# Shorter dependent chains on the Vector engine for the artanh scale and layer-norm statistics, with one Scalar-engine block moved earlier in its slot

A Trainium2 kernel in raw Bass, reviewed for correctness before it was run.

## The reference

~~~python
import numpy as np
import jax
import jax.numpy as jnp
def _softmax(x, axis=-1):
    return jax.nn.softmax(x, axis=axis)
def _gelu(x):
    return jax.nn.gelu(x, approximate=True)
def _silu(x):
    return jax.nn.silu(x)
def _sigmoid(x):
    return jax.nn.sigmoid(x)
def _layernorm(x, axis=-1, eps=1e-05):
    m = jnp.mean(x, axis=axis, keepdims=True)
    v = jnp.var(x, axis=axis, keepdims=True)
    return (x - m) / jnp.sqrt(v + eps)
def _scatter_add(tgt, idx, src, axis=0):
    return tgt.at[idx].add(src)
def _segment_sum(src, seg, n):
    return jax.ops.segment_sum(src, seg, n)
kernel_name = 'mk_adj_resnorm_d4_adj_r2_585aa7'
def setup_inputs(seed: int=0):
    np.random.seed(seed)
    _w = jnp.asarray
    def _rec_inputs():
        import jax
        import jax.numpy as jnp
        _gk = jax.random.key(seed)
        x = -1.56e-05 + 0.05755 * jax.random.normal(jax.random.fold_in(_gk, 1), (128, 128, 128), jnp.float32)
        _a = jax.random.bernoulli(jax.random.fold_in(_gk, 2), 0.125, (128, 128, 128))
        _a = jnp.logical_or(_a, jnp.eye(128, dtype=bool))
        _af = _a.astype(jnp.float32)
        _af = _af * jax.random.uniform(jax.random.fold_in(_gk, 3), (128, 128, 128), jnp.float32, 0.05, 0.00012207)
        adj = _af
        _nm = jnp.ones((128, 128), dtype=bool)
        nodemask = jnp.where(_nm, 1.0, 0.0).astype(jnp.float32)
        return (x, adj, nodemask)
    x, adj, nodemask = _rec_inputs()
    def _L0_gnn_setup():
        import jax, jax.numpy as jnp
        import numpy as np
        C = 1.0
        SQRT_C = jnp.float32(np.sqrt(C))
        MIN_NORM = 1e-15
        BALL_EPS = 0.004
        def _norm(x):
            return jnp.clip(jnp.linalg.norm(x, axis=-1, keepdims=True), MIN_NORM, None)
        def _artanh(x):
            return jnp.arctanh(jnp.clip(x, -1 + 1e-07, 1 - 1e-07))
        def logmap0(x):
            n = _norm(x)
            return _artanh(SQRT_C * n) * x / (SQRT_C * n)
        def expmap0(u):
            n = _norm(u)
            return jnp.tanh(SQRT_C * n) * u / (SQRT_C * n)
        def project(x):
            n = _norm(x)
            maxnorm = (1.0 - BALL_EPS) / SQRT_C
            return jnp.where(n > maxnorm, x * (maxnorm / n), x)
        key = jax.random.key(seed)
        k1, k2 = jax.random.split(key)
        B, N, D = (2, 4096, 128)
        x = project(expmap0(0.1 * jax.random.normal(k1, (B, N, D), dtype=jnp.float32)))
        adj = jax.random.uniform(k2, (B, N, N), dtype=jnp.float32) / N
        return {'x': x, 'adj': adj}
    _L0_gnn_all = _L0_gnn_setup()
    _L0_gnn_in = {k: v for k, v in _L0_gnn_all.items() if k in ()}
    del _L0_gnn_all
    def _L1_gnn_setup():
        import jax, jax.numpy as jnp
        import numpy as np
        B, N, D, C, L = (64, 256, 128, 128, 5)
        EDGE_P = 0.02
        def _gru_cell(m, h, w_ih, w_hh, b_ih, b_hh):
            gi = m @ w_ih.T + b_ih
            gh = h @ w_hh.T + b_hh
            i_r, i_z, i_n = jnp.split(gi, 3, axis=-1)
            h_r, h_z, h_n = jnp.split(gh, 3, axis=-1)
            r = jax.nn.sigmoid(i_r + h_r)
            z = jax.nn.sigmoid(i_z + h_z)
            n = jnp.tanh(i_n + r * h_n)
            return (1.0 - z) * n + z * h
        key = jax.random.key(seed)
        ks = jax.random.split(key, 8)
        x = jax.random.normal(ks[0], (B, N, D), dtype=jnp.float32)
        adj = (jax.random.uniform(ks[1], (B, N, N)) < EDGE_P).astype(jnp.float32)
        mask = jnp.ones((B, N), dtype=jnp.float32)
        s = 1.0 / np.sqrt(C).astype(np.float32)
        weight = jax.random.uniform(ks[2], (L, C, C), minval=-s, maxval=s, dtype=jnp.float32)
        w_ih = jax.random.uniform(ks[3], (3 * C, C), minval=-s, maxval=s, dtype=jnp.float32)
        w_hh = jax.random.uniform(ks[4], (3 * C, C), minval=-s, maxval=s, dtype=jnp.float32)
        b_ih = jax.random.uniform(ks[5], (3 * C,), minval=-s, maxval=s, dtype=jnp.float32)
        b_hh = jax.random.uniform(ks[6], (3 * C,), minval=-s, maxval=s, dtype=jnp.float32)
        return dict(x=x, adj=adj, mask=mask, weight=weight, w_ih=w_ih, w_hh=w_hh, b_ih=b_ih, b_hh=b_hh)
    _L1_gnn_all = _L1_gnn_setup()
    _L1_gnn_in = {k: v for k, v in _L1_gnn_all.items() if k in ('weight', 'w_ih', 'w_hh', 'b_ih', 'b_hh')}
    del _L1_gnn_all
    def _L2_gnn_setup():
        import jax, jax.numpy as jnp
        import numpy as np
        key = jax.random.key(seed)
        k1, k2, k3, k4 = jax.random.split(key, 4)
        B, N, d_in, d_out = (8, 1024, 128, 128)
        x = jax.random.normal(k1, (B, N, d_in), dtype=jnp.float32)
        adj_hat = jax.random.uniform(k2, (B, N, N), dtype=jnp.float32)
        W = jax.random.normal(k3, (d_out, d_in), dtype=jnp.float32) * (1.0 / np.sqrt(d_in))
        b = jax.random.normal(k4, (d_out,), dtype=jnp.float32) * 0.01
        return {'x': x, 'adj_hat': adj_hat, 'W': W, 'b': b}
    _L2_gnn_all = _L2_gnn_setup()
    _L2_gnn_in = {k: v for k, v in _L2_gnn_all.items() if k in ('W', 'b')}
    del _L2_gnn_all
    def _L3_gnn_setup():
        import jax, jax.numpy as jnp
        import numpy as np
        B, K, H = (32, 512, 128)
        LN_EPS = 1e-05
        def layer_norm(x, gamma, beta):
            mu = jnp.mean(x, axis=-1, keepdims=True)
            var = jnp.mean(jnp.square(x - mu), axis=-1, keepdims=True)
            return (x - mu) * jax.lax.rsqrt(var + LN_EPS) * gamma + beta
        key = jax.random.key(seed)
        k1, k2, k3, k4 = jax.random.split(key, 4)
        x = jax.random.normal(k1, (B, K, H), dtype=jnp.float32)
        adj = jax.random.uniform(k2, (B, K, K), dtype=jnp.float32)
        s = 1.0 / np.sqrt(H)
        W_rel = jax.random.normal(k3, (H, H), dtype=jnp.float32) * s
        b_rel = jnp.zeros((H,), dtype=jnp.float32)
        W_root = jax.random.normal(k4, (H, H), dtype=jnp.float32) * s
        ln_gamma = jnp.ones((H,), dtype=jnp.float32)
        ln_beta = jnp.zeros((H,), dtype=jnp.float32)
        return {'x': x, 'adj': adj, 'W_rel': W_rel, 'b_rel': b_rel, 'W_root': W_root, 'ln_gamma': ln_gamma, 'ln_beta': ln_beta}
    _L3_gnn_all = _L3_gnn_setup()
    _L3_gnn_in = {k: v for k, v in _L3_gnn_all.items() if k in ('W_rel', 'b_rel', 'W_root', 'ln_gamma', 'ln_beta')}
    del _L3_gnn_all
    return {'x': x, 'adj': adj, 'nodemask': nodemask, 'L1_gnn_weight': _L1_gnn_in['weight'], 'L1_gnn_w_ih': _L1_gnn_in['w_ih'], 'L1_gnn_w_hh': _L1_gnn_in['w_hh'], 'L1_gnn_b_ih': _L1_gnn_in['b_ih'], 'L1_gnn_b_hh': _L1_gnn_in['b_hh'], 'L2_gnn_W': _L2_gnn_in['W'], 'L2_gnn_b': _L2_gnn_in['b'], 'L3_gnn_W_rel': _L3_gnn_in['W_rel'], 'L3_gnn_b_rel': _L3_gnn_in['b_rel'], 'L3_gnn_W_root': _L3_gnn_in['W_root'], 'L3_gnn_ln_gamma': _L3_gnn_in['ln_gamma'], 'L3_gnn_ln_beta': _L3_gnn_in['ln_beta']}
def reference(x, adj, nodemask, L1_gnn_weight, L1_gnn_w_ih, L1_gnn_w_hh, L1_gnn_b_ih, L1_gnn_b_hh, L2_gnn_W, L2_gnn_b, L3_gnn_W_rel, L3_gnn_b_rel, L3_gnn_W_root, L3_gnn_ln_gamma, L3_gnn_ln_beta):
    import jax
    import jax.numpy as jnp
    def _L0_gnn_ref(x, adj):
        import jax, jax.numpy as jnp
        import numpy as np
        C = 1.0
        SQRT_C = jnp.float32(np.sqrt(C))
        MIN_NORM = 1e-15
        BALL_EPS = 0.004
        def _norm(x):
            return jnp.clip(jnp.linalg.norm(x, axis=-1, keepdims=True), MIN_NORM, None)
        def _artanh(x):
            return jnp.arctanh(jnp.clip(x, -1 + 1e-07, 1 - 1e-07))
        def logmap0(x):
            n = _norm(x)
            return _artanh(SQRT_C * n) * x / (SQRT_C * n)
        def expmap0(u):
            n = _norm(u)
            return jnp.tanh(SQRT_C * n) * u / (SQRT_C * n)
        def project(x):
            n = _norm(x)
            maxnorm = (1.0 - BALL_EPS) / SQRT_C
            return jnp.where(n > maxnorm, x * (maxnorm / n), x)
        x_tangent = logmap0(x)
        support_t = jnp.einsum('bij,bjd->bid', adj, x_tangent)
        return project(expmap0(support_t))
    def _L1_gnn_ref(x, adj, mask, weight, w_ih, w_hh, b_ih, b_hh):
        import jax, jax.numpy as jnp
        import numpy as np
        B, N, D, C, L = (64, 256, 128, 128, 5)
        EDGE_P = 0.02
        def _gru_cell(m, h, w_ih, w_hh, b_ih, b_hh):
            gi = m @ w_ih.T + b_ih
            gh = h @ w_hh.T + b_hh
            i_r, i_z, i_n = jnp.split(gi, 3, axis=-1)
            h_r, h_z, h_n = jnp.split(gh, 3, axis=-1)
            r = jax.nn.sigmoid(i_r + h_r)
            z = jax.nn.sigmoid(i_z + h_z)
            n = jnp.tanh(i_n + r * h_n)
            return (1.0 - z) * n + z * h
        A = (adj != 0).astype(x.dtype)
        h = x
        for l in range(weight.shape[0]):
            m = jnp.einsum('bnd,de->bne', h, weight[l])
            agg = jnp.einsum('bij,bid->bjd', A, m)
            h = _gru_cell(agg, h, w_ih, w_hh, b_ih, b_hh)
        return h * mask[..., None]
    def _L2_gnn_ref(x, adj_hat, W, b):
        import jax, jax.numpy as jnp
        import numpy as np
        N = adj_hat.shape[1]
        diag = jnp.diagonal(adj_hat, axis1=-2, axis2=-1)
        d = adj_hat.sum(axis=-1) - diag
        d_inv_sqrt = jnp.power(d, -0.5)
        dad = d_inv_sqrt[:, :, None] * adj_hat * d_inv_sqrt[:, None, :]
        h = jnp.einsum('bnd,od->bno', x, W) + b
        return jnp.einsum('bnm,bmo->bno', dad, h)
    def _L3_gnn_ref(x, adj, W_rel, b_rel, W_root, ln_gamma, ln_beta):
        import jax, jax.numpy as jnp
        import numpy as np
        B, K, H = (32, 512, 128)
        LN_EPS = 1e-05
        def layer_norm(x, gamma, beta):
            mu = jnp.mean(x, axis=-1, keepdims=True)
            var = jnp.mean(jnp.square(x - mu), axis=-1, keepdims=True)
            return (x - mu) * jax.lax.rsqrt(var + LN_EPS) * gamma + beta
        h = layer_norm(x, ln_gamma, ln_beta)
        agg = jnp.einsum('bij,bjh->bih', adj, h)
        conv = jnp.einsum('bkh,ho->bko', agg, W_rel) + b_rel + jnp.einsum('bkh,ho->bko', h, W_root)
        return x + jax.nn.relu(conv)
    x = _layernorm(x + _L0_gnn_ref(x, adj), axis=-1)
    x = _layernorm(x + _L1_gnn_ref(x, adj, nodemask, L1_gnn_weight, L1_gnn_w_ih, L1_gnn_w_hh, L1_gnn_b_ih, L1_gnn_b_hh), axis=-1)
    x = _layernorm(x + _L2_gnn_ref(x, adj, L2_gnn_W, L2_gnn_b), axis=-1)
    x = _layernorm(x + _L3_gnn_ref(x, adj, L3_gnn_W_rel, L3_gnn_b_rel, L3_gnn_W_root, L3_gnn_ln_gamma, L3_gnn_ln_beta), axis=-1)
    return x
_drawn_inputs = setup_inputs
def setup_inputs(seed=0):
    import zlib
    import numpy as np
    out = dict(_drawn_inputs(seed))
    spreads = {'L3_gnn_b_rel': (0.0, 0.275), 'L3_gnn_ln_gamma': (1.0, 0.2), 'L3_gnn_ln_beta': (0.0, 0.1)}
    factors = {'L2_gnn_b': 5.985}
    for name, (base, spread) in spreads.items():
        noise = np.random.default_rng([zlib.crc32(name.encode()), seed]).standard_normal(out[name].shape)
        drawn = base * np.exp(spread * noise) if base else spread * noise
        out[name] = jnp.asarray(drawn.astype(out[name].dtype))
    for name, factor in factors.items():
        out[name] = (out[name] * factor).astype(out[name].dtype)
    return out
~~~

## The kernel before

This version passed the check below.

Parts that the change does not touch are left out, as marked.

~~~python
from contextlib import ExitStack
import concourse.bass as bass
from concourse import mybir
F32 = mybir.dt.float32
F16 = mybir.dt.float16
I32 = mybir.dt.int32
ALU = mybir.AluOpType
ACT = mybir.ActivationFunctionType
AX = mybir.AxisListType
P = 128
C = 4
G = 4
W = C * P
BG = G * C
EPS = 1e-5
TINY_SQ = 1e-30
ATANH_MAX = 1.0 - 1e-7
BALL_MAX = 1.0 - 0.004
SERIES_BELOW = 0.25
SCALE_EXP = 8
PRE_IN, PRE_ART, PRE_XT, PRE_MM, PRE_BALL, PRE_V, PRE_LN, PRE_X1, PRE_X1T = 0, 4, 6, 7, 11, 12, 15, 16, 18
PRE_DINV = 11
POST_V2, POST_LN2, POST_X2, POST_X2T, POST_H, POST_Y = 0, 4, 5, 6, 6, 8
POST_LN3, POST_X3, POST_H3, POST_AGG, POST_CONV, POST_LN4, POST_OUT = 12, 13, 14, 15, 17, 21, 23
ART_STEPS = 20
BALL_STEPS = 2
LN_STEPS = 8
LN3_STEPS = 11
def build(nc, x, adj, nodemask, weight, w_ih, w_hh, b_ih, b_hh, w2, b2, w_rel, b_rel, w_root, gamma, beta, out):
    NB = x.shape[0] // BG
    L = weight.shape[0]
    S = L * G
    SN = S - G
    LOOP0, LOOP1 = 2, NB - 2
    with ExitStack() as ctx:
        def sb(name, shape, dt=F32):
            return ctx.enter_context(nc.sbuf_tensor(name, shape, dt))
        def pb(name, dt=F32):
            return ctx.enter_context(nc.psum_tensor(name, [P, 2048 // mybir.dt.size(dt)], dt))
        def sem(name):
            return ctx.enter_context(nc.semaphore(name))
        def sems(name, n):
            return [sem(f"{name}{i}") for i in range(n)]
        ident = sb("ident", [P, P])
        ident16 = sb("ident16", [P, P], F16)
        offdiag = sb("offdiag", [P, P])
        half16 = sb("half16", [P, 2, BG])
        w_hh_n = sb("w_hh_n", [P, 3, P])
        v_hi = sb("v_hi", [P, L, 3, P], F16)
# ... lines 50 to 73 left out
        x_tan = sb("x_tan", [P, 2, C, P])
        v1 = sb("v1", [P, G, C, P])
        x1_pre = sb("x1_pre", [P, G, C, P])
        act_junk = sb("act_junk", [P, C, P], F16)
# ... lines 78 to 136 left out
        names = """sumsq_done adj_off_done degree_done adjT_ps adjT_ready art_step art_ln_done dinv_pre_done dinv_mid_done
# ... lines 138 to 141 left out
            hT_ps v2_done st2_done ln2_step x2_ready x2T_ps x2T_ready h2_ps h2b_done h2s_ready y_ps v3_done st3_done
            ln3_step x3_ready h3g_done h3_ready h3T_ps agg3_ps h3T_ready agg3_ready conv_ps conv_done v4_done
            st4_done ln4_step out_ready
            art_norm art_max ball_max ball_norm ball_tanh ln1_pow ln2_pow ln3_pow ln4_pow ln1_ready ln2_ready ln3_ready ln3_factor ln4_ready""".split()
        (sumsq_done, adj_off_done, degree_done, adjT_ps, adjT_ready, art_step, art_ln_done, dinv_pre_done, dinv_mid_done,
         dinv_post_done, x_tan_ready, sup_ps, sup_ready, sup_sq_done, ball_step, v1_done, st1_done, ln1_step, x1_ready,
         n_first_hi, n_first_lo, x1T_ps, h_first_ready, hh_first_ready, hl_first_ready, linked_ready,
         agg_ps, agg_hi_ready, agg_lo_ready, gates_ps, r_ready, t_done, t2_done, cand_ready, z_ready, d_ready,
         zd_done, h_done, hh_ready, hl_ready, nt_ps, n_ready,
         hT_ps, v2_done, st2_done, ln2_step, x2_ready, x2T_ps, x2T_ready, h2_ps, h2b_done, h2s_ready, y_ps, v3_done,
         st3_done, ln3_step, x3_ready, h3g_done, h3_ready, h3T_ps, agg3_ps, h3T_ready, agg3_ready, conv_ps, conv_done,
         v4_done, st4_done, ln4_step, out_ready,
         art_norm, art_max, ball_max, ball_norm, ball_tanh, ln1_pow, ln2_pow, ln3_pow, ln4_pow, ln1_ready, ln2_ready, ln3_ready, ln3_factor, ln4_ready) = (sem(n) for n in names)
        def ge(eng, s, value):
            if not isinstance(value, int) or value > 0:
                eng.wait_ge(s, value)
        def live(batch):
            return not isinstance(batch, int) or 0 <= batch < NB
        def due(b, t, first, ahead):
            for g in range(G):
                if (first + g) % S == t:
                    batch = b + ahead - (first + g) // S
                    if live(batch):
                        yield batch, g
        def due_batch(b, t, first, ahead):
            batch = b + ahead - first // S
            return [batch] if first % S == t and live(batch) else []
        def earlier(b, t, back):
            batch, slot = (b, t - back) if t >= back else (b - 1, t - back + S)
            return [(batch, slot)] if live(batch) else []
        def following(b, t):
            batch, slot = (b, t + 1) if t < S - 1 else (b + 1, 0)
            return [(batch, slot)] if live(batch) else []
        def run(eng, slot):
            for b in range(-1, LOOP0):
                for t in range(S):
                    slot(b, t)
            with eng.Fori(LOOP0, LOOP1) as b:
                for t in range(S):
                    slot(b, t)
            for b in range(LOOP1, NB + 2):
                for t in range(S):
                    slot(b, t)
        def graphs(row):
            return row[:, :].unsqueeze(1).broadcast_to([P, C, P])
        def columns(small, g):
            return small[:, C * g:C * g + C].unsqueeze(2).broadcast_to([P, C, P])
        def col(small, g, c):
            return small[:, C * g + c:C * g + c + 1]
        RSTD, SHIFT, VAR, NEG_MEAN = 6, 7, 5, 3
        def ln_dve(dve, st, ln, step, steps, batch, st_done, eps=EPS):
            me, mo, qe, qo = st[:, :, 1], st[:, :, 4], st[:, :, 2], st[:, :, 5]
            ge(dve, st_done, G * batch + G)
            dve.tensor_tensor(ln[:, 0], me, mo, ALU.add).then_inc(step, 1)
            dve.tensor_tensor(ln[:, 1], me, mo, ALU.subtract).then_inc(step, 1)
            dve.tensor_tensor(ln[:, 2], qe, qo, ALU.add).then_inc(step, 1)
            ge(dve, step, steps * batch + 2)
            dve.tensor_tensor(ln[:, 3], ln[:, 1], ln[:, 1], ALU.mult).then_inc(step, 1)
            ge(dve, step, steps * batch + 4)
            dve.scalar_tensor_tensor(out=ln[:, 4], in0=ln[:, 3], scalar=P / 4.0, in1=ln[:, 2],
                                     op0=ALU.mult, op1=ALU.add).then_inc(step, 1)
            ge(dve, step, steps * batch + 5)
            dve.tensor_scalar(ln[:, VAR], ln[:, 4], 1.0 / P, None, ALU.mult).then_inc(step, 1)
            ge(dve, step, steps * batch + 6)
            dve.tensor_scalar(ln[:, 8], ln[:, VAR], eps, None, ALU.add).then_inc(step, 1)
            dve.tensor_scalar(ln[:, NEG_MEAN], ln[:, 0], -0.5, None, ALU.mult).then_inc(step, 1)
        def ln_pool(pool, ln, step, steps, batch, g, powered, done):
            part = slice(C * g, C * g + C)
            ge(pool, step, steps * (batch + 1))
            pool.tensor_tensor(ln[:, RSTD, part], ln[:, 8, part], half16[:, 1, part], ALU.pow).then_inc(powered, 1)
            ge(pool, powered, G * batch + g + 1)
            pool.tensor_tensor(ln[:, SHIFT, part], ln[:, NEG_MEAN, part], ln[:, RSTD, part], ALU.mult).then_inc(done, 1)
        SET_MASK, SET_W2, SET_V = 4, 5, 9
        block = ctx.enter_context(nc.Block())
        @block.sync
        def _(sp):
            def load_x(at, g):
                src = x[bass.ds(at, C), :, :].rearrange("c n d -> n c d")
                sp.dma_start(x_in[:, g], src).then_inc(x_loaded[g], 16)
            def load_adj(at, g):
                src = adj[bass.ds(at, C), :, :].rearrange("c i j -> i c j")
                sp.dma_start(adj_in[:, g], src).then_inc(adj_loaded[g], 16)
            for g in range(G):
                load_x(C * g, g)
                load_adj(C * g, g)
            loads = [
                (w_ih_n[:, :, :], w_ih.rearrange("(k p) c -> p k c", p=P)),
                (weight_n[:, :, :], weight.rearrange("l d c -> d l c")),
                (w_hh_n[:, :, :], w_hh.rearrange("(k p) c -> p k c", p=P)),
                (bi[:, :], b_ih.rearrange("(k p) -> p k", p=P)),
                (bh[:, :], b_hh.rearrange("(k p) -> p k", p=P)),
# ... lines 233 to 243 left out
            def counts(*values):
                return [v if isinstance(v, int) else sp.compute_val(v) for v in values]
            def slot(b, t):
                for q, g in due(b, t, POST_OUT, -1):
# ... lines 248 to 251 left out
                if t == 5 and live(b):
# ... lines 253 to 256 left out
                    for g in range(G):
                        x1_there, = counts(G * b + g + 1)
                        ge(sp, x1_ready, x1_there)
                        sp.dma_start(x1_post[:, g], x1_pre[:, g]).then_inc(x1_post_in[g], 16)
                if t >= S - G - 1 and t < S - 1 and live(b + 2):
                    g = t - (S - G - 1)
# ... lines 263 to 285 left out
        def _(pool):
            pool.memset(ident[:, :], 0.0).then_inc(s_const, 1)
            pool.memset(ident16[:, :], 0.0).then_inc(s_const, 1)
            pool.memset(offdiag[:, :], 1.0).then_inc(s_const, 1)
            pool.memset(half16[:, 0], 0.5).then_inc(s_const, 1)
            pool.memset(half16[:, 1], -0.5).then_inc(s_const, 1)
            pool.wait_ge(s_const, 5)
            for tile, fill in ((ident, 1.0), (ident16, 1.0), (offdiag, 0.0)):
# ... lines 294 to 296 left out
            def slot(b, t):
# ... lines 298 to 302 left out
                for m, u in earlier(b, t, 1):
                    h_old = h_first if u < G else h_st
                    ge(pool, cand_ready, S * m + u + 1)
                    pool.tensor_tensor(d_s[:, u % 2], h_old[:, u % G], c_s[:, u % 2], ALU.subtract).then_inc(d_ready, 1)
                for first, ahead, ln, step, steps, powered, ready in (
                        (PRE_LN, 1, ln1, ln1_step, LN_STEPS, ln1_pow, ln1_ready),
# ... lines 309 to 318 left out
                for q, g in due(b, t, POST_H3 + 1, -1):
                    ge(pool, h3g_done, G * q + g + 1)
                    pool.tensor_tensor(h3[:, g % 2], h3[:, g % 2], graphs(beta_row), ALU.add).then_inc(h3_ready, 1)
                for q, g in due(b, t, POST_LN3 + 1, -1):
                    part = slice(C * g, C * g + C)
                    pool.tensor_tensor(ln3[:, 10, part], ln3[:, 9, part], half16[:, 1, part], ALU.pow)\
                        .then_inc(ln3_factor, 1)
                for p, g in due(b, t, PRE_IN + 1, 1):
                    part = slice(C * g, C * g + C)
                    ge(pool, art_max, G * p + g + 1)
                    pool.tensor_tensor(art[:, 1, part], art[:, 0, part], half16[:, 0, part], ALU.pow).then_inc(art_norm, 1)
                for p, g in due(b, t, PRE_MM + 1, 1):
                    part = slice(C * g, C * g + C)
# ... lines 332 to 360 left out
        def _(act):
            act.wait_ge(s_set_pe, 1)
            act.activation(w_ihT[:, :, :].rearrange("p k c -> p (k c)"), p_hn[:, 0:3 * P], ACT.Copy).then_inc(s_set_act, 1)
            act.wait_ge(s_set_pe, 2)
            act.activation(weightT[:, 0:W], p_r[:, :], ACT.Copy).then_inc(s_set_act, 1)
            act.wait_ge(s_set_pe, 3)
            act.activation(weightT[:, W:L * P], p_in[:, 0:L * P - W], ACT.Copy).then_inc(s_set_act, 1)
            act.wait_ge(s_set_pe, 4)
            act.activation(maskT[:, :], p_z[:, 0:P], ACT.Copy).then_inc(s_set_act, 1)
            act.wait_ge(s_set_pe, 5)
            act.activation(w2T[:, :], p_z[:, P:2 * P], ACT.Copy).then_inc(s_set_act, 1)
            for k in range(3):
                act.wait_ge(s_set_pe, 6 + k)
                act.activation(vT[:, k, 0:W], (p_hn, p_r, p_in)[k][:, :], ACT.Copy).then_inc(s_set_act, 1)
            act.wait_ge(s_set_pe, 9)
            act.activation(vT[:, :, W:L * P], p_agg[:, 0:3 * P].rearrange("p (k c) -> p k c", k=3), ACT.Copy)\
                .then_inc(s_set_act, 1)
            for l in range(L + 1):
                act.wait_ge(s_set_pe, 10 + l)
                hi = v_hi[:, l] if l < L else u_hi[:, :, :]
                act.activation(hi, (p_a, p_b)[l % 2][:, 0:3 * P].rearrange("p (k c) -> p k c", k=3), ACT.Copy)\
                    .then_inc(s_set_act, 1)
            def apply(dst, src, ln, g, done):
                for c in range(C):
                    last = act.activation(dst[:, g, c], src[:, g, c], ACT.Identity, bias=col(ln[:, SHIFT], g, c),
                                          scale=col(ln[:, RSTD], g, c))
                last.then_inc(done, 1)
            def slot(b, t):
# ... lines 389 to 392 left out
                for m, u in following(b, t):
                    ge(act, agg_ps, S * m + u + 1)
                    act.activation(agg_hi[:, u % 2], p_agg[:, :], ACT.Copy).then_inc(agg_hi_ready, 1)
                for p, g in due(b, t, PRE_X1T, 1):
                    ge(act, x1T_ps, G * p + g + 1)
                    act.activation(h_first[:, g], p_a[:, :], ACT.Copy).then_inc(h_first_ready, 1)
                    act.activation(hh_first[:, g], p_a[:, :], ACT.Copy).then_inc(hh_first_ready, 1)
                for p, g in due(b, t, PRE_MM, 1):
                    ge(act, sup_ps, G * p + g + 1)
                    act.activation(v1[:, g], p_a[:, :].rearrange("p (c d) -> p c d", c=C), ACT.Copy)\
                        .then_inc(sup_ready, 1)
                for q, g in due(b, t, POST_X2T, -1):
                    ge(act, x2T_ps, G * q + g + 1)
                    ge(act, h2_ps, G * q + g - 1)
                    act.activation(x2T[:, g % 2], p_b[:, :], ACT.Copy).then_inc(x2T_ready, 1)
                if live(b):
                    ge(act, gates_ps, 4 * (S * b + t) + 4)
                    ge(act, zd_done, S * b + t - 1)
                    act.activation(z_s[:, t % 2], p_z[:, :], ACT.Sigmoid, bias=bias_rz[:, 1:2], scale=down[:, 1:2])\
                        .then_inc(z_ready, 1)
                    ge(act, t2_done, S * b + t + 1)
                    ge(act, h_done, S * b + t - 1)
                    act.activation(c_s[:, t % 2], t_s[:, t % 2], ACT.Tanh, bias=bi[:, 2:3], scale=down[:, 2:3])\
                        .then_inc(cand_ready, 1)
                for p, g in due(b, t, PRE_IN, 1):
                    ge(act, adjT_ps, G * p + g + 1)
                    ge(act, adjT_mid_in[g], 16 * p)
                    act.activation(adjT_pre[:, g].rearrange("p c i -> p (c i)"), p_a[:, :], ACT.Copy)\
                        .then_inc(adjT_ready, 1)
                for q, g in due(b, t, POST_AGG, -1):
                    ge(act, h3T_ps, G * q + g + 1)
                    ge(act, conv_ps, G * q + g - 1)
                    act.activation(h3T[:, g % 2], p_a[:, :], ACT.Copy).then_inc(h3T_ready, 1)
                    ge(act, agg3_ps, G * q + g + 1)
                    act.activation(agg3[:, g % 2], p_b[:, :], ACT.Copy).then_inc(agg3_ready, 1)
                for p, g in due(b, t, PRE_X1, 1):
                    ge(act, ln1_ready, G * p + g + 1)
                    ge(act, x1_post_in[g], 16 * p)
                    apply(x1_pre, v1, ln1, g, x1_ready)
                    ge(act, x1_ready, G * p + g + 1)
                    act.activation(n_first[:, g, 0], x1_pre[:, g], ACT.Copy).then_inc(n_first_hi, 1)
                for m, u in earlier(b, t, 1):
                    if u < SN:
                        ge(act, h_done, S * m + u + 1)
                        act.activation(hh_st[:, u % G], h_st[:, u % G], ACT.Copy).then_inc(hh_ready, 1)
                for q, g in due(b, t, POST_X2, -1):
                    ge(act, ln2_ready, G * q + g + 1)
                    apply(res, res, ln2, g, x2_ready)
                for q, g in due(b, t, POST_X3, -1):
                    ge(act, ln3_ready, G * q + g + 1)
                    apply(res, res, ln3, g, x3_ready)
                for p in due_batch(b, t, PRE_ART + 1, 1):
                    ge(act, art_step, ART_STEPS * p + 5)
                    act.activation(art[:, 8], art[:, 7], ACT.Ln).then_inc(art_ln_done, 1)
                for p in due_batch(b, t, PRE_BALL, 1):
                    ge(act, ball_norm, G * (p + 1))
                    act.activation(ball[:, 2], ball[:, 1], ACT.Tanh).then_inc(ball_tanh, 1)
                for p, g in due(b, t, PRE_IN, 1):
                    ge(act, x_loaded[g], 16 * (p + 1))
                    ge(act, sumsq_done, G * p + g)
                    for c in range(C):
                        last = act.activation(act_junk[:, c], x_in[:, g, c], ACT.Square, accum_out=col(sumsq, g, c))
                    last.then_inc(sumsq_done, 1)
                for p, g in due(b, t, PRE_MM, 1):
                    ge(act, sup_ready, G * p + g + 1)
                    ge(act, sup_sq_done, G * p + g)
                    for c in range(C):
                        last = act.activation(act_junk[:, c], v1[:, g, c], ACT.Square, accum_out=col(sup_sq, g, c))
                    last.then_inc(sup_sq_done, 1)
            run(act, slot)
        @block.vector
        def _(dve):
            dve.wait_ge(s_w[2], 16)
            dve.tensor_reduce(rowmax[:, :, 0], w_hh_n[:, :, :], AX.X, ALU.max, apply_absolute_value=True)\
                .then_inc(s_set_dve, 1)
# ... lines 468 to 475 left out
            down_i, up_i = down[:, :].bitcast(I32), up[:, :].bitcast(I32)
            dve.tensor_scalar(down_i, up_i, 0x7F800000, None, ALU.bitwise_and).then_inc(s_set_dve, 1)
            dve.wait_ge(s_set_dve, 5)
            dve.tensor_scalar(up_i, down_i, -1.0, float((254 + SCALE_EXP) << 23), ALU.mult, ALU.add).then_inc(s_set_dve, 1)
            dve.wait_ge(s_set_dve, 6)
            dve.tensor_scalar(down_i, up_i, -1.0, float(254 << 23), ALU.mult, ALU.add).then_inc(s_set_dve, 1)
            for k in range(3):
                dve.tensor_scalar(vT[:, k], vT[:, k], up[:, k:k + 1], None, ALU.mult).then_inc(s_set_dve, 1)
                dve.tensor_scalar(w_hh_n[:, k], w_hh_n[:, k], up[:, k:k + 1], None, ALU.mult).then_inc(s_set_dve, 1)
            dve.wait_ge(s_w[3], 16)
            dve.wait_ge(s_w[4], 16)
            dve.tensor_tensor(bias_rz[:, :], bi[:, :], bh[:, :], ALU.add).then_inc(s_set_dve, 1)
            dve.tensor_tensor(bias_hn[:, :], bh[:, 2:3], up[:, 2:3], ALU.mult).then_inc(s_set_dve, 1)
            for k, tile in ((8, w_rel_s), (9, w_root_s), (10, b_rel_row)):
                dve.wait_ge(s_w[k], 16)
                dve.tensor_scalar(tile[:, :], tile[:, :], 0.5, None, ALU.mult).then_inc(s_half, 1)
            for l in range(L + 1):
                dve.wait_ge(s_set_act, 10 + l)
                hi, lo = (v_hi[:, l], v_lo[:, l]) if l < L else (u_hi[:, :, :], u_lo[:, :, :])
                dve.tensor_tensor(lo, (p_a, p_b)[l % 2][:, 0:3 * P].rearrange("p (k c) -> p k c", k=3), hi, ALU.subtract)\
                    .then_inc(s_set_dve, 1)
# ... lines 497 to 501 left out
            def art_steps(p):
                k0 = ART_STEPS * p
                def ts(dst, src, wait, a, c_, oa, ob=ALU.bypass):
                    ge(dve, art_step, k0 + wait)
                    dve.tensor_scalar(dst, src, a, c_, oa, ob).then_inc(art_step, 1)
                def tt(dst, i0, i1, wait, op):
                    ge(dve, art_step, k0 + wait)
                    dve.tensor_tensor(dst, i0, i1, op).then_inc(art_step, 1)
                return k0, ts, tt
            def slot(b, t):
                n = S * b + t
                if live(b):
                    ge(dve, r_ready, n + 1)
                    dve.scalar_tensor_tensor(out=t_s[:, t % 2], in0=p_hn[:, :], scalar=bias_hn[:, 0:1],
                                             in1=r_s[:, t % 2], op0=ALU.add, op1=ALU.mult).then_inc(t_done, 1)
                for m, u in following(b, t):
                    ge(dve, agg_hi_ready, S * m + u + 1)
                    dve.tensor_tensor(agg_lo[:, u % 2], p_agg[:, :], agg_hi[:, u % 2], ALU.subtract)\
                        .then_inc(agg_lo_ready, 1)
                if live(b):
                    ge(dve, gates_ps, 4 * n + 3)
                    ge(dve, t_done, n + 1)
                    dve.tensor_tensor(t_s[:, t % 2], p_in[:, :], t_s[:, t % 2], ALU.add).then_inc(t2_done, 1)
                for p, g in due(b, t, PRE_IN + 1, 1):
                    part = slice(C * g, C * g + C)
                    ge(dve, sumsq_done, G * p + g + 1)
                    dve.tensor_scalar(art[:, 0, part], sumsq[:, part], TINY_SQ, None, ALU.max).then_inc(art_max, 1)
                for p, g in due(b, t, PRE_MM + 1, 1):
                    part = slice(C * g, C * g + C)
                    ge(dve, sup_sq_done, G * p + g + 1)
                    dve.tensor_scalar(ball[:, 0, part], sup_sq[:, part], TINY_SQ, None, ALU.max).then_inc(ball_max, 1)
                for q, g in due(b, t, POST_CONV, -1):
                    ge(dve, conv_ps, G * q + g + 1)
                    ge(dve, out_stored[g], 16 * q)
                    dve.tensor_tensor(v4[:, g], p_b[:, :].rearrange("p (c d) -> p c d", c=C), graphs(b_rel_row),
                                      ALU.add).then_inc(conv_done, 1)
                for m, u in earlier(b, t, 1):
                    ge(dve, z_ready, S * m + u + 1)
                    ge(dve, d_ready, S * m + u + 1)
                    dve.tensor_tensor(d_s[:, u % 2], z_s[:, u % 2], d_s[:, u % 2], ALU.mult).then_inc(zd_done, 1)
                    ge(dve, zd_done, S * m + u + 1)
                    if u < G:
                        ge(dve, hT_ps, G * (m - 1) + u + 1)
                    dve.tensor_tensor(h_st[:, u % G], c_s[:, u % 2], d_s[:, u % 2], ALU.add).then_inc(h_done, 1)
                if live(b) and 2 <= t < SN + 2:
                    u = t - 2
                    ge(dve, nt_ps, SN * b + u + 1)
                    dve.tensor_copy(n_st[:, u % G].rearrange("p s c d -> p (s c d)"), p_nt[:, :]).then_inc(n_ready, 1)
                for q, g in due(b, t, POST_CONV, -1):
                    ge(dve, conv_done, G * q + g + 1)
                    dve.scalar_tensor_tensor(out=v4[:, g], in0=v4[:, g], scalar=0.0, in1=res[:, g],
                                             op0=ALU.max, op1=ALU.add).then_inc(v4_done, 1)
                    bn(v4, g, st4, st4_done, v4_done, G * q + g + 1)
                for q, g in due(b, t, POST_H, -1):
                    ge(dve, h2_ps, G * q + g + 1)
                    ge(dve, y_ps, G * q + g - 1)
                    dve.tensor_tensor(h2[:, g % 2], p_b[:, :].rearrange("p (c d) -> p c d", c=C), graphs(b2_row), ALU.add)\
                        .then_inc(h2b_done, 1)
                for p in due_batch(b, t, PRE_ART + 1, 1):
                    k0, ts, tt = art_steps(p)
                    ge(dve, art_norm, G * (p + 1))
                    ts(art[:, 2], art[:, 1], 0, ATANH_MAX, None, ALU.min)
                    ts(art[:, 3], art[:, 2], 1, 1.0, None, ALU.add)
                    ts(art[:, 4], art[:, 2], 2, -1.0, 1.0, ALU.mult, ALU.add)
                    ge(dve, art_step, k0 + 3)
                    dve.reciprocal(art[:, 5], art[:, 4]).then_inc(art_step, 1)
                    tt(art[:, 7], art[:, 3], art[:, 5], 4, ALU.mult)
                    ge(dve, art_step, k0 + 5)
                    dve.reciprocal(art[:, 6], art[:, 1]).then_inc(art_step, 1)
                    tt(art[:, 3], art[:, 2], art[:, 2], 6, ALU.mult)
                    ts(art[:, 4], art[:, 3], 7, 1.0 / 15, None, ALU.mult)
                    for i, k in enumerate((13, 11, 9, 7, 5, 3)):
                        ge(dve, art_step, k0 + 8 + i)
                        dve.scalar_tensor_tensor(out=art[:, 4], in0=art[:, 4], scalar=1.0 / k, in1=art[:, 3],
                                                 op0=ALU.add, op1=ALU.mult).then_inc(art_step, 1)
                    ts(art[:, 5], art[:, 4], 14, 1.0, None, ALU.add)
                    ts(art[:, 10], art[:, 2], 15, SERIES_BELOW, None, ALU.is_lt)
                for p in due_batch(b, t, PRE_ART + 2, 1):
                    k0, ts, tt = art_steps(p)
                    ge(dve, art_ln_done, p + 1)
                    ge(dve, art_step, k0 + 16)
                    dve.scalar_tensor_tensor(out=art[:, 9], in0=art[:, 8], scalar=0.5, in1=art[:, 6],
                                             op0=ALU.mult, op1=ALU.mult).then_inc(art_step, 1)
                    tt(art[:, 11], art[:, 5], art[:, 9], 17, ALU.subtract)
                    tt(art[:, 11], art[:, 11], art[:, 10], 18, ALU.mult)
                    tt(tan_scale[:, :], art[:, 11], art[:, 9], 19, ALU.add)
                for p in due_batch(b, t, PRE_BALL + 1, 1):
                    k0 = BALL_STEPS * p
                    ge(dve, ball_norm, G * (p + 1))
                    dve.reciprocal(ball[:, 3], ball[:, 1]).then_inc(ball_step, 1)
                    ge(dve, ball_tanh, p + 1)
                    ge(dve, ball_step, k0 + 1)
                    dve.scalar_tensor_tensor(out=ball[:, 3], in0=ball[:, 2], scalar=BALL_MAX, in1=ball[:, 3],
                                             op0=ALU.min, op1=ALU.mult).then_inc(ball_step, 1)
                for p, g in due(b, t, PRE_V, 1):
                    ge(dve, ball_step, BALL_STEPS * (p + 1))
                    for c in range(C):
                        last = dve.scalar_tensor_tensor(out=v1[:, g, c], in0=v1[:, g, c], scalar=col(ball[:, 3], g, c),
                                                        in1=x_in[:, g, c], op0=ALU.mult, op1=ALU.add)
                    last.then_inc(v1_done, 1)
                    bn(v1, g, st1, st1_done, v1_done, G * p + g + 1)
                for q, g in due(b, t, POST_H3, -1):
                    ge(dve, x3_ready, G * q + g + 1)
                    ge(dve, ln3_factor, G * q + g + 1)
                    ge(dve, agg3_ps, G * q + g - 1)
                    for c in range(C):
                        last = dve.scalar_tensor_tensor(out=h3[:, g % 2, c], in0=res[:, g, c], scalar=col(ln3[:, 10], g, c),
                                                        in1=gamma_row[:, :], op0=ALU.mult, op1=ALU.mult)
                    last.then_inc(h3g_done, 1)
                for q, g in due(b, t, POST_OUT, -1):
                    ge(dve, ln4_ready, G * q + g + 1)
                    for c in range(C):
                        last = dve.tensor_scalar(v4[:, g, c], v4[:, g, c], col(ln4[:, RSTD], g, c),
                                                 col(ln4[:, SHIFT], g, c), ALU.mult, ALU.add)
                    last.then_inc(out_ready, 1)
                if t == PRE_ART - 1:
                    if live(b - 1):
                        ge(dve, dinv_mid_done, b)
                        ge(dve, v3_done, G * (b - 1))
                        dve.tensor_copy(dinv_post[:, :], dinv_mid[:, :])\
                            .then_inc(dinv_post_done, 1)
                    if live(b):
                        ge(dve, dinv_pre_done, G * (b + 1))
                        ge(dve, dinv_post_done, b)
                        dve.tensor_copy(dinv_mid[:, :], dinv_pre[:, :])\
                            .then_inc(dinv_mid_done, 1)
                for q in due_batch(b, t, POST_LN2, -1):
                    ln_dve(dve, st2, ln2, ln2_step, LN_STEPS, q, st2_done)
                for q in due_batch(b, t, POST_LN4, -1):
                    ln_dve(dve, st4, ln4, ln4_step, LN_STEPS, q, st4_done, EPS / 4)
                for p in due_batch(b, t, PRE_LN, 1):
                    ln_dve(dve, st1, ln1, ln1_step, LN_STEPS, p, st1_done)
                for q in due_batch(b, t, POST_LN3, -1):
                    ln_dve(dve, st3, ln3, ln3_step, LN3_STEPS, q, st3_done)
                    k0 = LN3_STEPS * q
                    ge(dve, ln3_step, k0 + 7)
                    dve.reciprocal(ln3[:, 9], ln3[:, 8]).then_inc(ln3_step, 1)
                    ge(dve, ln3_step, k0 + 9)
                    dve.tensor_tensor(ln3[:, 9], ln3[:, 9], ln3[:, VAR], ALU.mult).then_inc(ln3_step, 1)
                    ge(dve, ln3_step, k0 + 10)
                    dve.tensor_scalar(ln3[:, 9], ln3[:, 9], EPS, None, ALU.add).then_inc(ln3_step, 1)
                for p, g in due(b, t, PRE_IN, 1):
                    if g == 0:
                        ge(dve, dinv_pre_done, G * p)
                    ge(dve, adj_off_done, G * p + g + 1)
                    dve.tensor_reduce(degree[:, C * g:C * g + C], adj_off[:, g % 2], AX.X, ALU.add)\
                        .then_inc(degree_done, 1)
                if t >= S - G and live(b + 1):
                    g = t - (S - G)
                    ge(dve, agg_ps, S * b + t + 1)
                    ge(dve, adj_loaded[g], 16 * (b + 2))
                    dve.tensor_scalar(linked[:, g], adj_in[:, g].rearrange("p c j -> p (c j)"), 0.0, None,
                                      ALU.not_equal).then_inc(linked_ready, 1)
                for q, g in due(b, t, POST_Y, -1):
                    ge(dve, y_ps, G * q + g + 1)
                    for c in range(C):
                        last = dve.scalar_tensor_tensor(out=res[:, g, c], in0=p_a[:, P * c:P * c + P],
                                                        scalar=col(dinv_post, g, c), in1=res[:, g, c],
                                                        op0=ALU.mult, op1=ALU.add)
                    last.then_inc(v3_done, 1)
                    bn(res, g, st3, st3_done, v3_done, G * q + g + 1)
                for q, g in due(b, t, POST_V2, -1):
                    ge(dve, hT_ps, G * q + g + 1)
                    ge(dve, mask_in, 16 * (q + 1))
                    ge(dve, x1_post_in[g], 16 * (q + 1))
                    for c in range(C):
                        last = dve.scalar_tensor_tensor(out=res[:, g, c], in0=p_b[:, P * c:P * c + P],
                                                        scalar=col(mask_post, g, c), in1=x1_post[:, g, c],
                                                        op0=ALU.mult, op1=ALU.add)
                    last.then_inc(v2_done, 1)
                    bn(res, g, st2, st2_done, v2_done, G * q + g + 1)
            run(dve, slot)
        @block.tensor
        def _(pe):
# ... lines 676 to 715 left out
            def next_iteration():
                for k, v in reader.items():
                    if v:
                        reader[k] = (v[0], v[1], v[2] - 1, v[3])
            def split3(bank, hi, lo, xh, xl, start, stop, before_lo=None):
                pe.matmul(bank[:, :], hi, xh, start=start, stop=False)
                pe.matmul(bank[:, :], lo, xh, start=False, stop=False)
# ... lines 723 to 741 left out
            def slot(b, t):
# ... lines 743 to 766 left out
                for p, g in due(b, t, PRE_X1T, 1):
                    ge(pe, x1_ready, G * p + g + 1)
                    claim(b, "a")
                    turn(p_a, lambda c: x1_pre[:, g, c], C).then_inc(x1T_ps, 1)
                    read_by(b, "a", hh_first_ready, off_of(PRE_X1T, g, 1), g)
                for q, g in due(b, t, POST_CONV, -1):
# ... lines 773 to 841 left out
_INS = ['x', 'adj', 'nodemask', 'L1_gnn_weight', 'L1_gnn_w_ih', 'L1_gnn_w_hh', 'L1_gnn_b_ih', 'L1_gnn_b_hh',
        'L2_gnn_W', 'L2_gnn_b', 'L3_gnn_W_rel', 'L3_gnn_b_rel', 'L3_gnn_W_root', 'L3_gnn_ln_gamma', 'L3_gnn_ln_beta']
_OUTS = [((128, 128, 128), 'float32')]
def kernel(**inputs):
# ... lines 846 to 851 left out
    for name in _INS:
        a = _np.ascontiguousarray(inputs[name])
        arrays[f"in_{name}_dram"] = a
        args.append(nc.dram_tensor(f"in_{name}_dram", a.shape, _mybir.dt.from_np(a.dtype), kind="ExternalInput").ap())
    for i, (shape, dtype) in enumerate(_OUTS):
        dt = _mybir.dt.from_np(_np.dtype(dtype))
        args.append(nc.dram_tensor(f"out_{i}_dram", shape, dt, kind="ExternalOutput").ap())
# ... lines 859 to 863 left out
~~~

## The change

The change shortens the serial Vector-engine chains that produce the artanh scale and the four layer-norm statistics. It starts independent instructions early, lowers each wait to the step it needs, and fuses the 1/P scaling with the epsilon addition. The artanh series loses its two highest terms, which are negligible below 0.25, and work rows are renamed so that square, series, log and mask can overlap. The Scalar engine applies the first layer norm ahead of the adjacency and aggregate evacuations, so x1 is ready sooner.

~~~diff
--- before.py
+++ after.py
@@ -16,16 +16,17 @@
 TINY_SQ = 1e-30
 ATANH_MAX = 1.0 - 1e-7
 BALL_MAX = 1.0 - 0.004
 SERIES_BELOW = 0.25
+SERIES = (11, 9, 7, 5, 3)
 SCALE_EXP = 8
 PRE_IN, PRE_ART, PRE_XT, PRE_MM, PRE_BALL, PRE_V, PRE_LN, PRE_X1, PRE_X1T = 0, 4, 6, 7, 11, 12, 15, 16, 18
 PRE_DINV = 11
 POST_V2, POST_LN2, POST_X2, POST_X2T, POST_H, POST_Y = 0, 4, 5, 6, 6, 8
 POST_LN3, POST_X3, POST_H3, POST_AGG, POST_CONV, POST_LN4, POST_OUT = 12, 13, 14, 15, 17, 21, 23
-ART_STEPS = 20
+ART_STEPS = 18
 BALL_STEPS = 2
-LN_STEPS = 8
+LN_STEPS = 7
 LN3_STEPS = 11
 def build(nc, x, adj, nodemask, weight, w_ih, w_hh, b_ih, b_hh, w2, b2, w_rel, b_rel, w_root, gamma, beta, out):
     NB = x.shape[0] // BG
     L = weight.shape[0]
@@ -187,29 +188,28 @@
         def columns(small, g):
             return small[:, C * g:C * g + C].unsqueeze(2).broadcast_to([P, C, P])
         def col(small, g, c):
             return small[:, C * g + c:C * g + c + 1]
-        RSTD, SHIFT, VAR, NEG_MEAN = 6, 7, 5, 3
+        NEG_MEAN, VAR, RSTD, SHIFT, VAR_EPS = 1, 5, 6, 7, 8
         def ln_dve(dve, st, ln, step, steps, batch, st_done, eps=EPS):
             me, mo, qe, qo = st[:, :, 1], st[:, :, 4], st[:, :, 2], st[:, :, 5]
             ge(dve, st_done, G * batch + G)
+            dve.tensor_tensor(ln[:, 1], me, mo, ALU.subtract).then_inc(step, 1)
             dve.tensor_tensor(ln[:, 0], me, mo, ALU.add).then_inc(step, 1)
-            dve.tensor_tensor(ln[:, 1], me, mo, ALU.subtract).then_inc(step, 1)
             dve.tensor_tensor(ln[:, 2], qe, qo, ALU.add).then_inc(step, 1)
+            ge(dve, step, steps * batch + 1)
+            dve.tensor_tensor(ln[:, 3], ln[:, 1], ln[:, 1], ALU.mult).then_inc(step, 1)
             ge(dve, step, steps * batch + 2)
-            dve.tensor_tensor(ln[:, 3], ln[:, 1], ln[:, 1], ALU.mult).then_inc(step, 1)
+            dve.tensor_scalar(ln[:, NEG_MEAN], ln[:, 0], -0.5, None, ALU.mult).then_inc(step, 1)
             ge(dve, step, steps * batch + 4)
             dve.scalar_tensor_tensor(out=ln[:, 4], in0=ln[:, 3], scalar=P / 4.0, in1=ln[:, 2],
                                      op0=ALU.mult, op1=ALU.add).then_inc(step, 1)
-            ge(dve, step, steps * batch + 5)
-            dve.tensor_scalar(ln[:, VAR], ln[:, 4], 1.0 / P, None, ALU.mult).then_inc(step, 1)
             ge(dve, step, steps * batch + 6)
-            dve.tensor_scalar(ln[:, 8], ln[:, VAR], eps, None, ALU.add).then_inc(step, 1)
-            dve.tensor_scalar(ln[:, NEG_MEAN], ln[:, 0], -0.5, None, ALU.mult).then_inc(step, 1)
+            dve.tensor_scalar(ln[:, VAR_EPS], ln[:, 4], 1.0 / P, eps, ALU.mult, ALU.add).then_inc(step, 1)
         def ln_pool(pool, ln, step, steps, batch, g, powered, done):
             part = slice(C * g, C * g + C)
             ge(pool, step, steps * (batch + 1))
-            pool.tensor_tensor(ln[:, RSTD, part], ln[:, 8, part], half16[:, 1, part], ALU.pow).then_inc(powered, 1)
+            pool.tensor_tensor(ln[:, RSTD, part], ln[:, VAR_EPS, part], half16[:, 1, part], ALU.pow).then_inc(powered, 1)
             ge(pool, powered, G * batch + g + 1)
             pool.tensor_tensor(ln[:, SHIFT, part], ln[:, NEG_MEAN, part], ln[:, RSTD, part], ALU.mult).then_inc(done, 1)
         SET_MASK, SET_W2, SET_V = 4, 5, 9
         block = ctx.enter_context(nc.Block())
@@ -413,8 +413,14 @@
                     ge(act, t2_done, S * b + t + 1)
                     ge(act, h_done, S * b + t - 1)
                     act.activation(c_s[:, t % 2], t_s[:, t % 2], ACT.Tanh, bias=bi[:, 2:3], scale=down[:, 2:3])\
                         .then_inc(cand_ready, 1)
+                for p, g in due(b, t, PRE_X1, 1):
+                    ge(act, ln1_ready, G * p + g + 1)
+                    ge(act, x1_post_in[g], 16 * p)
+                    apply(x1_pre, v1, ln1, g, x1_ready)
+                    ge(act, x1_ready, G * p + g + 1)
+                    act.activation(n_first[:, g, 0], x1_pre[:, g], ACT.Copy).then_inc(n_first_hi, 1)
                 for p, g in due(b, t, PRE_IN, 1):
                     ge(act, adjT_ps, G * p + g + 1)
                     ge(act, adjT_mid_in[g], 16 * p)
                     act.activation(adjT_pre[:, g].rearrange("p c i -> p (c i)"), p_a[:, :], ACT.Copy)\
@@ -424,14 +430,8 @@
                     ge(act, conv_ps, G * q + g - 1)
                     act.activation(h3T[:, g % 2], p_a[:, :], ACT.Copy).then_inc(h3T_ready, 1)
                     ge(act, agg3_ps, G * q + g + 1)
                     act.activation(agg3[:, g % 2], p_b[:, :], ACT.Copy).then_inc(agg3_ready, 1)
-                for p, g in due(b, t, PRE_X1, 1):
-                    ge(act, ln1_ready, G * p + g + 1)
-                    ge(act, x1_post_in[g], 16 * p)
-                    apply(x1_pre, v1, ln1, g, x1_ready)
-                    ge(act, x1_ready, G * p + g + 1)
-                    act.activation(n_first[:, g, 0], x1_pre[:, g], ACT.Copy).then_inc(n_first_hi, 1)
                 for m, u in earlier(b, t, 1):
                     if u < SN:
                         ge(act, h_done, S * m + u + 1)
                         act.activation(hh_st[:, u % G], h_st[:, u % G], ACT.Copy).then_inc(hh_ready, 1)
@@ -441,10 +441,10 @@
                 for q, g in due(b, t, POST_X3, -1):
                     ge(act, ln3_ready, G * q + g + 1)
                     apply(res, res, ln3, g, x3_ready)
                 for p in due_batch(b, t, PRE_ART + 1, 1):
-                    ge(act, art_step, ART_STEPS * p + 5)
-                    act.activation(art[:, 8], art[:, 7], ACT.Ln).then_inc(art_ln_done, 1)
+                    ge(act, art_step, ART_STEPS * p + 7)
+                    act.activation(art[:, 11], art[:, 7], ACT.Ln).then_inc(art_ln_done, 1)
                 for p in due_batch(b, t, PRE_BALL, 1):
                     ge(act, ball_norm, G * (p + 1))
                     act.activation(ball[:, 2], ball[:, 1], ACT.Tanh).then_inc(ball_tanh, 1)
                 for p, g in due(b, t, PRE_IN, 1):
@@ -560,32 +560,31 @@
                 for p in due_batch(b, t, PRE_ART + 1, 1):
                     k0, ts, tt = art_steps(p)
                     ge(dve, art_norm, G * (p + 1))
                     ts(art[:, 2], art[:, 1], 0, ATANH_MAX, None, ALU.min)
+                    dve.reciprocal(art[:, 6], art[:, 1]).then_inc(art_step, 1)
+                    ts(art[:, 4], art[:, 2], 1, -1.0, 1.0, ALU.mult, ALU.add)
                     ts(art[:, 3], art[:, 2], 1, 1.0, None, ALU.add)
-                    ts(art[:, 4], art[:, 2], 2, -1.0, 1.0, ALU.mult, ALU.add)
                     ge(dve, art_step, k0 + 3)
                     dve.reciprocal(art[:, 5], art[:, 4]).then_inc(art_step, 1)
-                    tt(art[:, 7], art[:, 3], art[:, 5], 4, ALU.mult)
-                    ge(dve, art_step, k0 + 5)
-                    dve.reciprocal(art[:, 6], art[:, 1]).then_inc(art_step, 1)
-                    tt(art[:, 3], art[:, 2], art[:, 2], 6, ALU.mult)
-                    ts(art[:, 4], art[:, 3], 7, 1.0 / 15, None, ALU.mult)
-                    for i, k in enumerate((13, 11, 9, 7, 5, 3)):
-                        ge(dve, art_step, k0 + 8 + i)
-                        dve.scalar_tensor_tensor(out=art[:, 4], in0=art[:, 4], scalar=1.0 / k, in1=art[:, 3],
+                    tt(art[:, 8], art[:, 2], art[:, 2], 1, ALU.mult)
+                    tt(art[:, 7], art[:, 3], art[:, 5], 5, ALU.mult)
+                    ts(art[:, 9], art[:, 8], 6, 1.0 / SERIES[0], None, ALU.mult)
+                    ts(art[:, 10], art[:, 2], 1, SERIES_BELOW, None, ALU.is_lt)
+                    for i, k in enumerate(SERIES[1:]):
+                        ge(dve, art_step, k0 + (9 + i if i else 8))
+                        dve.scalar_tensor_tensor(out=art[:, 9], in0=art[:, 9], scalar=1.0 / k, in1=art[:, 8],
                                                  op0=ALU.add, op1=ALU.mult).then_inc(art_step, 1)
-                    ts(art[:, 5], art[:, 4], 14, 1.0, None, ALU.add)
-                    ts(art[:, 10], art[:, 2], 15, SERIES_BELOW, None, ALU.is_lt)
+                    ts(art[:, 9], art[:, 9], 13, 1.0, None, ALU.add)
                 for p in due_batch(b, t, PRE_ART + 2, 1):
                     k0, ts, tt = art_steps(p)
                     ge(dve, art_ln_done, p + 1)
-                    ge(dve, art_step, k0 + 16)
-                    dve.scalar_tensor_tensor(out=art[:, 9], in0=art[:, 8], scalar=0.5, in1=art[:, 6],
+                    ge(dve, art_step, k0 + 14)
+                    dve.scalar_tensor_tensor(out=art[:, 5], in0=art[:, 11], scalar=0.5, in1=art[:, 6],
                                              op0=ALU.mult, op1=ALU.mult).then_inc(art_step, 1)
-                    tt(art[:, 11], art[:, 5], art[:, 9], 17, ALU.subtract)
-                    tt(art[:, 11], art[:, 11], art[:, 10], 18, ALU.mult)
-                    tt(tan_scale[:, :], art[:, 11], art[:, 9], 19, ALU.add)
+                    tt(art[:, 9], art[:, 9], art[:, 5], 15, ALU.subtract)
+                    tt(art[:, 9], art[:, 9], art[:, 10], 16, ALU.mult)
+                    tt(tan_scale[:, :], art[:, 9], art[:, 5], 17, ALU.add)
                 for p in due_batch(b, t, PRE_BALL + 1, 1):
                     k0 = BALL_STEPS * p
                     ge(dve, ball_norm, G * (p + 1))
                     dve.reciprocal(ball[:, 3], ball[:, 1]).then_inc(ball_step, 1)
@@ -633,10 +632,11 @@
                     ln_dve(dve, st1, ln1, ln1_step, LN_STEPS, p, st1_done)
                 for q in due_batch(b, t, POST_LN3, -1):
                     ln_dve(dve, st3, ln3, ln3_step, LN3_STEPS, q, st3_done)
                     k0 = LN3_STEPS * q
+                    dve.tensor_scalar(ln3[:, VAR], ln3[:, 4], 1.0 / P, None, ALU.mult).then_inc(ln3_step, 1)
                     ge(dve, ln3_step, k0 + 7)
-                    dve.reciprocal(ln3[:, 9], ln3[:, 8]).then_inc(ln3_step, 1)
+                    dve.reciprocal(ln3[:, 9], ln3[:, VAR_EPS]).then_inc(ln3_step, 1)
                     ge(dve, ln3_step, k0 + 9)
                     dve.tensor_tensor(ln3[:, 9], ln3[:, 9], ln3[:, VAR], ALU.mult).then_inc(ln3_step, 1)
                     ge(dve, ln3_step, k0 + 10)
                     dve.tensor_scalar(ln3[:, 9], ln3[:, 9], EPS, None, ALU.add).then_inc(ln3_step, 1)
~~~

## The check

The check is the build for the chip, then a run in the instruction-level simulator with its race detector on. The run must end, and the outputs must be finite and agree with the reference within bounds. The ways it can end:

A. it passes
B. a data race: two accesses to the same memory (SBUF, PSUM or DRAM) that nothing orders, a PSUM bank conflict among them
C. a semaphore race: a wait that different increments can meet, or an increment or clear that is not ordered with a wait and can change what the wait sees
D. deadlock or hang: instructions wait on each other for ever, whether the build finds the cycle, the simulator stops, or the run times out
E. NaN or inf turns up in an output or on the way
F. wrong values: finite, but they differ from the reference by more than the check allows
G. a read of memory that was never written or still holds another tile's data, or an access out of bounds
H. the build refuses the kernel: no space, an operand or instruction that the hardware rules do not allow, or a check of the builder such as low-precision accumulation
I. the chip stops the program with an error

## The review, before the run

**Layer-norm chain, counts.** The increments are: 1 difference (row 1), 2 sum (row 0), 3 row 2, 4 square (row 3), 5 NEG_MEAN, 6 row 4, 7 VAR_EPS. That is 7, matching `LN_STEPS = 7`. For ln3, VAR is 8, the reciprocal 9, the product 10 and the EPS add 11, matching `LN3_STEPS = 11`. Read-after-write waits hold:
- The square waits +1 for row 1, and NEG_MEAN waits +2 for row 0.
- Row 4 waits +4 for rows 2 and 3, and VAR_EPS waits +6 for row 4.
- ln3's VAR follows that same +6 wait, and its consumer waits +9.

**Layer-norm chain, row reuse.** NEG_MEAN moved from row 3 to row 1. Row 1 is also the input of the square: `dve.tensor_tensor(ln[:, 3], ln[:, 1], ln[:, 1], ALU.mult)`, whose completion is count +4. The next instruction is `dve.tensor_scalar(ln[:, NEG_MEAN], ln[:, 0], -0.5, ...)`, after only `ge(dve, step, steps * batch + 2)`.

On the first batch the write to row 1 needs `ln1_step >= 2`, which the sum alone satisfies. The square may still be in flight. No semaphore orders its read before the overwrite; only program order on one engine does.

The old code wrote row 3 after waiting +6, past that row's last reader at count 5. Elsewhere this kernel guards same-engine reuse explicitly. `ge(dve, dinv_post_done, b)` stands between a copy that reads `dinv_mid` and one that overwrites it. `ge(act, sumsq_done, G * p + g)` stands before `act_junk` is rewritten.

In-order streaming may make the value right in practice. A detector that requires completion ordering will still report the pair. Every call to `ln_dve` has it, starting with ln1 at slot 15 of b = -1. This is the place that deserves the least trust.

**Rows against Pool.** Pool reads rows 1 and 8 of batch p. The Vector engine rewrites row 1 for p+1 only after `st_done`. For ln1 that chain passes through v1's rewrite by the Scalar engine, which follows the apply that waited on `ln1_ready`. The other norms have equivalent chains. Safe.

**artanh counts.** The first part makes 14 increments: art2, art6, art4, art3, art5, art8, art7, art9, art10, four series steps, and the +1. The loop waits are 8, 10, 11, 12. The tail adds 15 to 18, matching `ART_STEPS = 18`.

The Scalar engine's Ln waits for 7, which is art7's increment. Row 5 is reused at step 15 after a wait of 14; its reader was step 7. Row 11 is rewritten only after the previous batch's step 15. Row 6 is rewritten after the wait at `k0`. Safe.

**Numerics.** The series is 1 + x²/3 + … + x¹⁰/11. The first dropped term at 0.25 is about 4.6e-9. Select and log formulas are unchanged. The fused `1.0 / P, eps, ALU.mult, ALU.add` is the same formula, and ln4 still gets EPS/4.

**Moved Scalar-engine block.** PRE_X1 runs at slots 16–19 and overlaps POST_AGG at 16–18. It needs `ln1_ready`, produced by Pool in the same slot. That does not need this slot's `h3T_ready` or `agg3_ready`, which feed the later convolution. The `x1_post_in` DMA was issued at slot 5. No cycle found.

**Semaphores.** `art_step` and each `ln*_step` have one incrementing engine. Visible cross-engine waits scale with the constants.

**Shapes and initialisation.** Rows 8 of ln and 11 of art already existed. VAR is no longer written for ln1, ln2 and ln4, and no visible line reads it there.

Chances: A 36%, B 56%, C 1%, D 2%, E 1%, F 2%, G 1%, H 1%, I 0%.

Forecast: B

## The result

The version failed with a data race.

~~~text
RaceCondition: Single-core race (core 0)
WRITE(ln1) without proper synchronization with prior op READ(ln1) which is DVE instruction #92, but this WRITE is only synchronized with DVE instructions through #90.
Prior Instruction I-4236 : DVE TensorTensor wait:S[ln1_step]>=1 out=[dt.float32@ln1_set+48:[[144, 128], [1, 16]]] in=[dt.float32@ln1_set+16:[[144, 128], [1, 16]], dt.float32@ln1_set+16:[[144, 128], [1, 16]]] op=AluOpType.mult  update:S[ln1_step]++1
Current Instruction I-4238 : DVE TensorScalarPtr wait:S[ln1_step]>=2 out=[dt.float32@ln1_set+16:[[144, 128], [1, 16]]] in=[dt.float32@ln1_set:[[144, 128], [1, 16]], -0.5] op0=AluOpType.mult reverse0=False op1=AluOpType.bypass reverse1=False apply_transpose=False is_tensor_scalar_addr=False is_scalar_tensor_tensor=False is_tensor_tensor_scan=False negate_second_output=False  update:S[ln1_step]++1
~~~

## The repair

A later version passed the same check. Against the failing version:

~~~diff
--- before.py
+++ after.py
@@ -183,19 +183,19 @@
             for b in range(LOOP1, NB + 2):
                 for t in range(S):
                     slot(b, t)
         def graphs(row):
             return row[:, :].unsqueeze(1).broadcast_to([P, C, P])
         def columns(small, g):
             return small[:, C * g:C * g + C].unsqueeze(2).broadcast_to([P, C, P])
         def col(small, g, c):
             return small[:, C * g + c:C * g + c + 1]
-        NEG_MEAN, VAR, RSTD, SHIFT, VAR_EPS = 1, 5, 6, 7, 8
+        NEG_MEAN, VAR, RSTD, SHIFT, VAR_EPS = 0, 5, 6, 7, 8
         def ln_dve(dve, st, ln, step, steps, batch, st_done, eps=EPS):
             me, mo, qe, qo = st[:, :, 1], st[:, :, 4], st[:, :, 2], st[:, :, 5]
             ge(dve, st_done, G * batch + G)
             dve.tensor_tensor(ln[:, 1], me, mo, ALU.subtract).then_inc(step, 1)
             dve.tensor_tensor(ln[:, 0], me, mo, ALU.add).then_inc(step, 1)
             dve.tensor_tensor(ln[:, 2], qe, qo, ALU.add).then_inc(step, 1)
             ge(dve, step, steps * batch + 1)
             dve.tensor_tensor(ln[:, 3], ln[:, 1], ln[:, 1], ALU.mult).then_inc(step, 1)
             ge(dve, step, steps * batch + 2)
~~~

## Why

The fault is a write-after-read pair inside `ln_dve`, created by the new row constant `NEG_MEAN, VAR, RSTD, SHIFT, VAR_EPS = 1, 5, 6, 7, 8` together with the earlier place of the negated mean. Row 1 of `ln` holds the difference of the two means, and the square reads it: `dve.tensor_tensor(ln[:, 3], ln[:, 1], ln[:, 1], ALU.mult)`. The next instruction overwrites row 1: `dve.tensor_scalar(ln[:, NEG_MEAN], ln[:, 0], -0.5, None, ALU.mult)`. Its only guard is `ge(dve, step, steps * batch + 2)`.

The increments of `step` in one call come in this order: 1 difference (row 1), 2 sum (row 0), 3 row 2, 4 square, 5 negated mean, 6 row 4, 7 row 8. A wait for 2 covers the difference and the sum. It says nothing of the square, whose completion is the fourth increment.

The message gives the same account. Each row is 16 elements wide, so `ln1_set+16` is row 1 and `ln1_set+48` is row 3. The prior instruction, waiting for `ln1_step` to reach 1, reads row 1 twice and writes row 3: it is the square of batch 0. The current one, waiting for 2, reads row 0 and writes row 1.

The tool calls the square DVE instruction #92 and says that the write is synchronised only through #90. If the tool numbers Vector instructions one by one, the sum is #90, row 2 is #91 and the square is #92, which agrees with the wait of 2. Batch 0 of ln1 is due at `t == 15` of `b == -1`, because `PRE_LN` is 15, `S` is 20 and `ahead` is 1.

The version that passed earlier put the negated mean in row 3 and issued it after `ge(dve, step, steps * batch + 6)`. Row 3's last reader there, the `scalar_tensor_tensor` into row 4, was the fifth increment, so the wait covered it.

The repair changes one line: `NEG_MEAN` becomes 0. The instruction now reads and writes row 0 in place. Row 0 has one earlier access in the batch, the sum that writes it, and that sum is the second increment, which the existing wait for 2 covers. The square still reads row 1, but nothing overwrites row 1 until the next batch, which comes after the waits for 4 and 6.

This is a cure, not a silencing: the two instructions no longer touch the same bytes. The constant serves all four layer norms and also Pool's `ln[:, NEG_MEAN, part]`, so reader and writer move together.

Everything else in the change stays in the repaired version, which passed: the reordered layer-norm instructions, `LN_STEPS = 7`, the artanh schedule with `ART_STEPS = 18`, the shorter series and the moved Scalar-engine block. None of these needed a repair.

Moving `ge(dve, step, steps * batch + 4)` ahead of the negated mean should also order the pair, at the price of a later start (not run). The message printed holds one report, so it is not shown that ln2, ln3 and ln4 would have been reported too, although they run the same code.

## On a chip

Harm on a chip is doubtful and not settled. The Trainium skill, page "VectorE: DVE Perf Modes", reports measured stale reads for an unguarded read-after-write on this engine, but nothing for a later instruction that overwrites an earlier one's input. The two run in program order on one engine, so the square has probably read row 1 before the overwrite lands; that is inference from the code and was not run.

## The review in hindsight

The review named the cause and the letter. The deciding step was to list the increments of `step` with the row each one writes, and then to ask for row 1 who still reads it when `NEG_MEAN` lands there. It found "whose completion is count +4" against a wait of 2, and placed the first instance at ln1 in slot 15 of b = -1, which agrees with the tool's report on ln1 with waits of 1 and 2.

It also found the right standard in the kernel itself: `ge(dve, dinv_post_done, b)` guards a same-engine reuse between two copies. That showed that program order alone is not what this kernel relies on there.

One small flaw is in the wording "which the sum alone satisfies". The count reaches 2 through the difference and the sum together. The conclusion does not depend on it.

## What to carry to other kernels

When waits on the Vector engine are lowered to the step that an instruction's inputs need, check its output as well: every earlier reader and writer of the bytes it overwrites must lie at or below the awaited count, or be covered by another wait or an explicit drain. When scratch rows are renumbered in the same change, list the last reader of each row with its count. In this report the race detector did not accept program order on the Vector engine as ordering for a write-after-read. In the repair, updating row 0 in place needed no further wait, because the wait for 2 already covered that row's one earlier access in the batch.
